# Reordering of the per-quad instruction streams on the Scalar, Vector and Tensor engines in the attention phase

A Trainium2 kernel in raw Bass, reviewed for correctness before it was run.

## The reference

~~~python
import numpy as np
import jax
import jax.numpy as jnp
def _softmax(x, axis=-1):
    return jax.nn.softmax(x, axis=axis)
def _gelu(x):
    return jax.nn.gelu(x, approximate=True)
def _silu(x):
    return jax.nn.silu(x)
def _sigmoid(x):
    return jax.nn.sigmoid(x)
def _layernorm(x, axis=-1, eps=1e-05):
    m = jnp.mean(x, axis=axis, keepdims=True)
    v = jnp.var(x, axis=axis, keepdims=True)
    return (x - m) / jnp.sqrt(v + eps)
def _scatter_add(tgt, idx, src, axis=0):
    return tgt.at[idx].add(src)
def _segment_sum(src, seg, n):
    return jax.ops.segment_sum(src, seg, n)
kernel_name = 'mk_prb_d1_jaxref_r4_4a2708'
def setup_inputs(seed: int=0):
    np.random.seed(seed)
    _w = jnp.asarray
    def _L0_attn_setup():
        import jax, jax.numpy as jnp
        import numpy as np
        B, S, D_MODEL, H, D = (2, 512, 256, 16, 64)
        SCALE = 1.0 / float(np.sqrt(D))
        def _rope(t, c, s):
            d2 = t.shape[-1] // 2
            t1, t2 = (t[..., :d2], t[..., d2:])
            return jnp.concatenate([t1 * c - t2 * s, t1 * s + t2 * c], axis=-1)
        key = jax.random.key(seed)
        ks = jax.random.split(key, 5)
        x = jax.random.normal(ks[0], (B, S, D_MODEL), jnp.float32)
        qkv_w = jax.random.normal(ks[1], (3 * H * D, D_MODEL), jnp.float32) * 0.02
        out_w = jax.random.normal(ks[2], (D_MODEL, H * D), jnp.float32) * 0.02
        bias_p = jax.random.uniform(ks[3], (H, 1, 1), jnp.float32) * 2.0
        bias_a = jax.random.uniform(ks[4], (H, 1, 1), jnp.float32)
        rope_freqs = 10000.0 ** (-jnp.arange(D // 2, dtype=jnp.float32) / (D // 2))
        return {'x': x, 'qkv_w': qkv_w, 'out_w': out_w, 'bias_p': bias_p, 'bias_a': bias_a, 'rope_freqs': rope_freqs}
    _L0_attn_in = _L0_attn_setup()
    def _L0_ffn_setup():
        import jax, jax.numpy as jnp
        import numpy as np
        key = jax.random.key(seed)
        k1, k2, k3, k4 = jax.random.split(key, 4)
        B, T, M = (4, 512, 256)
        E, F = (16, 1024)
        x = jax.random.normal(k1, (B, T, M), dtype=jnp.float32) * 0.02
        Wg = jax.random.normal(k2, (M, E), dtype=jnp.float32) * 0.02
        w1 = jax.random.normal(k3, (E, M, F), dtype=jnp.float32) * 0.02
        w2 = jax.random.normal(k4, (E, F, M), dtype=jnp.float32) * 0.02
        return {'x': x, 'Wg': Wg, 'w1': w1, 'w2': w2}
    _L0_ffn_in = _L0_ffn_setup()
    _d = {'L0_attn_x': _L0_attn_in['x'], 'L0_attn_qkv_w': _L0_attn_in['qkv_w'], 'L0_attn_out_w': _L0_attn_in['out_w'], 'L0_attn_bias_p': _L0_attn_in['bias_p'], 'L0_attn_bias_a': _L0_attn_in['bias_a'], 'L0_attn_rope_freqs': _L0_attn_in['rope_freqs'], 'L0_ffn_Wg': _L0_ffn_in['Wg'], 'L0_ffn_w1': _L0_ffn_in['w1'], 'L0_ffn_w2': _L0_ffn_in['w2']}
    _x0 = _d['L0_attn_x']
    _d['L0_attn_x'] = jax.random.normal(jax.random.fold_in(jax.random.key(seed), 1), (8, 512, 256), dtype=_x0.dtype)
    del _x0
    return _d
def reference(L0_attn_x, L0_attn_qkv_w, L0_attn_out_w, L0_attn_bias_p, L0_attn_bias_a, L0_attn_rope_freqs, L0_ffn_Wg, L0_ffn_w1, L0_ffn_w2):
    def _L0_attn_ref(x, qkv_w, out_w, bias_p, bias_a, rope_freqs):
        import jax, jax.numpy as jnp
        import numpy as np
        B, S, D_MODEL, H, D = (2, 512, 256, 16, 64)
        SCALE = 1.0 / float(np.sqrt(D))
        def _rope(t, c, s):
            d2 = t.shape[-1] // 2
            t1, t2 = (t[..., :d2], t[..., d2:])
            return jnp.concatenate([t1 * c - t2 * s, t1 * s + t2 * c], axis=-1)
        Bb, Ss, _ = x.shape
        qkv = (x @ qkv_w.T).reshape(Bb, Ss, 3, H, D)
        q = qkv[:, :, 0].transpose(0, 2, 1, 3)
        k = qkv[:, :, 1].transpose(0, 2, 1, 3)
        v = qkv[:, :, 2].transpose(0, 2, 1, 3)
        pos = jnp.arange(Ss, dtype=jnp.float32)
        ang = pos[:, None] * rope_freqs[None, :]
        c = jnp.cos(ang)[None, None]
        s = jnp.sin(ang)[None, None]
        q = _rope(q, c, s)
        k = _rope(k, c, s)
        scores = jnp.einsum('bhqd,bhkd->bhqk', q, k) * SCALE
        p = jnp.maximum(bias_p, 0.01)
        a = jnp.maximum(bias_a, 0.01)
        dist = jnp.abs(pos[None, :] - pos[:, None])
        kb = -p * jnp.log1p(a * dist)
        attn = jax.nn.softmax(scores + kb[None], axis=-1)
        out = jnp.einsum('bhqk,bhkd->bhqd', attn, v)
        out = out.transpose(0, 2, 1, 3).reshape(Bb, Ss, H * D)
        return out @ out_w.T
    def _L0_ffn_ref(x, Wg, w1, w2):
        import jax, jax.numpy as jnp
        import numpy as np
        d = x.shape[-1]
        xr = x.reshape(-1, d)
        S = xr.shape[0]
        E = Wg.shape[1]
        C = (S + E - 1) // E
        gate = jax.nn.softmax(xr @ Wg, axis=-1)
        idx = jnp.argmax(gate, axis=1)
        gates_s = jnp.take_along_axis(gate, idx[:, None], axis=1)[:, 0]
        onehot = jax.nn.one_hot(idx, E, dtype=jnp.int32)
        loc = jnp.sum((jnp.cumsum(onehot, axis=0) - 1) * onehot, axis=1)
        valid = loc < C
        loc_pad = jnp.minimum(loc, C)
        dispatched = jnp.zeros((E, C + 1, d), dtype=x.dtype).at[idx, loc_pad].set(xr)
        dispatched = dispatched[:, :C]
        h = jax.nn.relu(jnp.einsum('ecm,emf->ecf', dispatched, w1))
        expert_out = jnp.einsum('ecf,efm->ecm', h, w2)
        gathered = expert_out[idx, jnp.minimum(loc, C - 1)]
        combined = gathered * (gates_s * valid.astype(x.dtype))[:, None]
        return combined.reshape(x.shape)
    x = L0_attn_x
    xn = _layernorm(x, axis=-1)
    x = x + _L0_attn_ref(xn, L0_attn_qkv_w, L0_attn_out_w, L0_attn_bias_p, L0_attn_bias_a, L0_attn_rope_freqs) + _L0_ffn_ref(xn, L0_ffn_Wg, L0_ffn_w1, L0_ffn_w2)
    return x
_drawn_inputs = setup_inputs
def setup_inputs(seed=0):
    import zlib
    import numpy as np
    out = dict(_drawn_inputs(seed))
    spreads = {}
    factors = {'L0_attn_rope_freqs': 64.0,
     'L0_ffn_Wg': 3.836,
     'L0_ffn_w1': 4.492,
     'L0_ffn_w2': 3.725,
     'L0_attn_bias_p': 2.733,
     'L0_attn_bias_a': 3.211}
    for name, (base, spread) in spreads.items():
        noise = np.random.default_rng([zlib.crc32(name.encode()), seed]).standard_normal(out[name].shape)
        drawn = base * np.exp(spread * noise) if base else spread * noise
        out[name] = jnp.asarray(drawn.astype(out[name].dtype))
    for name, factor in factors.items():
        out[name] = (out[name] * factor).astype(out[name].dtype)
    return out
~~~

## The kernel before

This version passed the check below.

Parts that the change does not touch are left out, as marked.

~~~python
from contextlib import ExitStack
import concourse.bass as bass
from concourse import mybir
F32 = mybir.dt.float32
F16 = mybir.dt.float16
I32 = mybir.dt.int32
U32 = mybir.dt.uint32
ALU = mybir.AluOpType
ACT = mybir.ActivationFunctionType
AX_X = mybir.AxisListType.X
P = 128
BANK = 512
NB, S, M = 8, 512, 256
H, D = 16, 64
E, F, C = 16, 1024, 256
TOK = NB * S
NT = TOK // P
TPB = S // P
KT = M // P
NG, HG = 4, 4
SW = S + (TPB - 1) * P
EPS = 1e-5
TWO_PI_PARTS = (6.28125, 0.0019340515136718750, 1.2554228305816650e-06, 3.8192e-10)
INV_TWO_PI = 0.15915494309189535
PI_BELOW = 3.1415925
ROUND = 12582912.0
P_SCALE = 16384.0
PAIRS = NG * HG * TPB // 2
EARLY_SCATTERS = 24
FILLS = 6
# ... lines 31 to 46 left out
def layer(nc, x, qkv_w, out_w, bias_p, bias_a, rope_freqs, wg, w1, w2, out):
    x_tiles = x.rearrange("b (t p) m -> p (b t) m", p=P)
    xt_dram = nc.dram_tensor("xt_dram", (NB, P, 2 * KT * S), F16, kind="Internal").ap()
    slots_dram = nc.dram_tensor("slots_dram", (E * C, M), F32, kind="Internal").ap()
    expert_dram = nc.dram_tensor("expert_dram", (E * C, M), F32, kind="Internal").ap()
    source_dram = nc.dram_tensor("source_dram", (NB, P, TPB), U32, kind="Internal").ap()
    gate_dram = nc.dram_tensor("gate_dram", (NB, P, TPB), F32, kind="Internal").ap()
    with ExitStack() as whole:
        def keep(name, shape, dt=F32):
            return whole.enter_context(nc.sbuf_tensor(name, shape, dt))
        def sem(name):
            return whole.enter_context(nc.semaphore(name))
# ... lines 59 to 72 left out
        with ExitStack() as early:
            raw = early.enter_context(nc.sbuf_tensor("raw", [P, 2, 2, 2048], F32))
            xa = early.enter_context(nc.sbuf_tensor("xa", [P, NT, M], F32))
            scatter_to = early.enter_context(nc.sbuf_tensor("scatter_to", [P, NT], U32))
# ... lines 77 to 95 left out
def prepare(nc, sem, x_tiles, qkv_w, out_w, bias_p, bias_a, rope_freqs, wg, w1, w2, xt_dram, slots_dram,
            source_dram, gate_dram, ident, wt, wot, cos, sin, scale, inverse, score_scale, y_scale, coef,
            slope, strips, raw, xa, scatter_to, scattered, ld_we):
    GROUPS = 4
    GT = NT // GROUPS
    with ExitStack() as ctx:
        def sb(name, shape, dt=F32):
            return ctx.enter_context(nc.sbuf_tensor(name, shape, dt))
# ... lines 104 to 133 left out
        psx = [ctx.enter_context(nc.psum_tensor(f"psx{i}", [P, KT, S], F32)) for i in range(2)]
        psw = [ctx.enter_context(nc.psum_tensor(f"psw{i}", [P, BANK], F32)) for i in range(2)]
        psg = ctx.enter_context(nc.psum_tensor("psg", [P, BANK], F32))
        psn = ctx.enter_context(nc.psum_tensor("psn", [P, BANK], F32))
# ... lines 138 to 154 left out
        NW = 3 * H * D // P * KT // 4
        NWO = H * D // P // 2
# ... lines 157 to 444 left out
def experts(nc, sem, w1, w2, slots_dram, expert_dram, ident, raw, xa, scatter_to, scattered, ld_w, xt_dram, xcur, x_loaded):
    FT = F // P
    CT = C // P
    SCALING = 10
    with ExitStack() as ctx:
        def sb(name, shape, dt=F32):
            return ctx.enter_context(nc.sbuf_tensor(name, shape, dt))
# ... lines 452 to 468 left out
        psd = ctx.enter_context(nc.psum_tensor("psd", [P, KT, C], F32))
        psh = [ctx.enter_context(nc.psum_tensor(f"psh{i}", [P, BANK], F32)) for i in range(4)]
        pso = [ctx.enter_context(nc.psum_tensor(f"pso{i}", [P, CT, M], F32)) for i in range(2)]
        psn = ctx.enter_context(nc.psum_tensor("psn_e", [P, BANK], F32))
# ... lines 473 to 631 left out
        def _(pe):
            PARTS = ((0, 0), (0, 1), (1, 0))
# ... lines 634 to 691 left out
def attention(nc, sem, x, out, xt_dram, xcur, x_loaded, expert_dram, source_dram, gate_dram, ident, wt, wot, cos, sin,
              score_scale, y_scale, strips):
    with ExitStack() as ctx:
        def sb(name, shape, dt=F32):
            return ctx.enter_context(nc.sbuf_tensor(name, shape, dt))
# ... lines 697 to 711 left out
        yacc = sb("yacc", [P, TPB, M])
        res = sb("res", [P, TPB, M])
        got = sb("got", [P, 2, M])
        source = sb("source", [P, TPB], U32)
        gate = sb("gate_now", [P, TPB])
        proj0 = prob[:, 0:2]
        prod0 = pt_pe[:].rearrange("p r a q k c -> p (r a q k c)").bitcast(F32).rearrange("p (i s) -> p i s", i=4)
        ps_s = [ctx.enter_context(nc.psum_tensor(f"ps_s{i}", [P, BANK], F32)) for i in range(HG)]
        ps_t = ctx.enter_context(nc.psum_tensor("ps_t", [P, 2, BANK], F32))
        ps_o = ctx.enter_context(nc.psum_tensor("ps_o", [P, BANK], F32))
        ps_x = ctx.enter_context(nc.psum_tensor("ps_x", [P, BANK], F32))
        chain = sem("chain_c")
        residual_loaded, y_stored = sem("residual_loaded"), sem("y_stored")
        routes_loaded = sem("routes_loaded")
        gathered = sem("gathered")
        weighted, combined = sem("weighted"), sem("combined")
        scored = sem("scored")
        negated = sem("negated")
        exp_done = sem("exp_done")
        turned, turned_hi, turned_lo = sem("turned"), sem("turned_hi"), sem("turned_lo")
        prob_hi, prob_lo = sem("prob_hi"), sem("prob_lo")
        turned_by_dma = [sem(f"turned_by_dma{r}") for r in range(2)]
        pv_done = sem("pv_done")
        ctx_read = sem("ctx_read")
        ctx_hi, ctx_lo, ctx_turned = sem("ctx_hi"), sem("ctx_lo"), sem("ctx_turned")
        filled, x_free = sem("filled"), sem("x_free")
        val_hi = sem("val_hi")
        turned_parts = sem("rotations")
        parts_hi, parts_lo = sem("parts_hi"), sem("parts_lo")
        FIRST_FILLS = [(F, "qk", i) for F in range(2) for i in range(4)] + [(F, "v", i) for F in range(2) for i in range(2)]
        POSITIONS = (("qk", 0), ("qk", 1), ("v", 0), ("v", 1), ("qk", 2), ("qk", 3), ("y", 0), ("y", 1))
        QUADS = NG * TPB
        def fills_before(b, l):
            n = 2 * FILLS + PAIRS * b + l
            n = n - (min(max(l - 6, 0), 2) if b == 0 else 2)
            if b == NB - 1:
                n -= sum(m // 8 >= 2 and m % 8 < FILLS for m in range(l))
            return n
        def y_fills(b, j):
            return fills_before(b, 8 * j + 8)
        def wait(eng, s, v):
            if v > 0:
                eng.wait_ge(s, v)
        def ahead(b, j):
            return None if b == NB - 1 and j >= 2 else 4 * b + j + 2
        def fill_at(b, l):
            j, k = divmod(l, 8)
            what, i = POSITIONS[k]
            if what == "y":
                return (what, i, None) if b or j else None
            return (what, i, ahead(b, j)) if ahead(b, j) else None
        def over_quads(quad):
            for n in range(NB * QUADS):
                quad(n, *divmod(n, QUADS))
        block = ctx.enter_context(nc.Block())
        @block.sync
        def _(sp):
            def turn_probs(n):
                wait(sp, pv_done, 2 * (n - 1))
                sp.wait_ge(prob_lo, n + 1)
                sp.dma_start_transpose(pt_dma[:, n % 2].rearrange("p a q k c -> p (a q k) c"),
                                       prob_parts[:, n % 2].rearrange("p a q s -> p (a q s)")).then_inc(turned_by_dma[n % 2], 16)
            def turn_context(group):
                wait(sp, filled, y_fills(*divmod(group, NG)))
                sp.wait_ge(ctx_lo, 2 * group + 2)
                sp.dma_start_transpose(ot[:].rearrange("p a t k c -> p (a t k) c"),
                                       ctx_parts[:].rearrange("p a t c -> p (a t c)")).then_inc(ctx_turned, 16)
            def load_x(b):
                sp.dma_start(xcur[:].rearrange("p h k s -> p (h k s)"), xt_dram[b]).then_inc(x_loaded, 16)
            def load_routes(b):
                wait(sp, combined, 2 * b)
                sp.dma_start(source[:], source_dram[b]).then_inc(routes_loaded, 16)
                sp.dma_start(gate[:], gate_dram[b]).then_inc(routes_loaded, 16)
            def quad(n, b, q):
                if n >= 6 and n % 4 == 2:
                    turn_context(n // 4 - 1)
                if q == 5 and b < NB - 1:
                    load_routes(b + 1)
                if q == 7 and b < NB - 1:
                    sp.wait_ge(filled, fills_before(b, 14))
                    load_x(b + 1)
                if n:
                    turn_probs(n - 1)
            load_routes(0)
            over_quads(quad)
            turn_probs(NB * QUADS - 1)
            turn_context(NB * NG - 1)
            sp.wait_ge(x_free, fills_before(NB - 1, PAIRS) + 2)
            sp.dma_start(out[NB - 1].rearrange("(t p) m -> p t m", p=P), yacc[:]).then_inc(y_stored, 16)
            sp.wait_ge(y_stored, 16 * NB)
        @block.gpsimd
        def _(pool):
            def rotate(F, w, fills):
                done = 6 * (2 * F + w)
                pool.wait_ge(x_free, fills)
                wait(pool, turned_parts, done)
                wait(pool, parts_lo, 2 * F + w)
                for half, (first, second, op) in enumerate(((cos, sin, ALU.subtract), (sin, cos, ALU.add))):
                    nc.gpsimd.tensor_tensor(rot[:, half, :], proj[:, w, 0, :], first[:], ALU.mult).then_inc(turned_parts, 1)
                    wait(pool, turned_parts, done + 3 * half)
                    nc.gpsimd.tensor_tensor(prod[:], proj[:, w, 1, :], second[:], ALU.mult).then_inc(turned_parts, 1)
                    pool.wait_ge(turned_parts, done + 3 * half + 2)
                    nc.gpsimd.tensor_tensor(rot[:, half, :], rot[:, half, :], prod[:], op).then_inc(turned_parts, 1)
            def high(F, w):
                done = 6 * (2 * F + w)
                pool.wait_ge(turned_parts, done + 6)
                wait(pool, scored, 16 * (F - 2))
                nc.gpsimd.tensor_copy(parts[:, F % 3, w, 0], rot[:]).then_inc(parts_hi, 1)
            def low(F, w):
                pool.wait_ge(parts_hi, 2 * F + w + 1)
                nc.gpsimd.tensor_tensor(parts[:, F % 3, w, 1], rot[:], parts[:, F % 3, w, 0], ALU.subtract).then_inc(parts_lo, 1)
            def gather(b, half):
                if half == 0:
                    pool.wait_ge(routes_loaded, 32 * b + 32)
                wait(pool, combined, 2 * b + half)
                for i in range(2):
                    nc.gpsimd.indirect_dma_start(
                        got[:, i, :], None, expert_dram[:, :],
                        bass.IndirectOffsetOnAxis(ap=source[:, 2 * half + i:2 * half + i + 1], axis=0),
                        bounds_check=E * C - 1, oob_is_err=False).then_inc(gathered, 16)
            def combine(b, half):
                pool.wait_ge(gathered, 64 * b + 32 * half + 32)
                pool.wait_ge(residual_loaded, 16 * b + 16)
                two = slice(2 * half, 2 * half + 2)
                nc.gpsimd.tensor_tensor(got[:], got[:], gate[:, two].unsqueeze(2).to_broadcast([P, 2, M]), ALU.mult).then_inc(weighted, 1)
                pool.wait_ge(weighted, 2 * b + half + 1)
                nc.gpsimd.tensor_tensor(res[:, two, :], res[:, two, :], got[:], ALU.add).then_inc(combined, 1)
            gather(0, 0)
            rotate(1, 0, FIRST_FILLS.index((1, "qk", 1)) + 1)
            low(1, 0)
            rotate(1, 1, FIRST_FILLS.index((1, "qk", 3)) + 1)
            low(1, 1)
            combine(0, 0)
            gather(0, 1)
            for b in range(NB):
                for j in range(NG):
                    F = ahead(b, j)
                    if F:
                        rotate(F, 0, fills_before(b, 8 * j) + 2)
                        high(F, 0)
                        low(F, 0)
                    if b == 0 and j == 0:
                        combine(0, 1)
                    if b < NB - 1 and j:
                        if j > 1:
                            combine(b + 1, j - 2)
                        if j < 3:
                            gather(b + 1, j - 1)
                    if F:
                        rotate(F, 1, fills_before(b, 8 * j) + 6)
                        high(F, 1)
                        low(F, 1)
        @block.scalar
        def _(act):
            def read_qk(F, i, fill, to):
                w = i // 2
                act.wait_ge(filled, fill + 1)
                if F >= 2:
                    wait(act, turned_parts, 6 * (2 * F - 2 + w) + 5)
                nc.scalar.copy(to[:, w, i % 2, :], ps_x[:]).then_inc(x_free, 1)
            def read_val(F, i, fill):
                act.wait_ge(filled, fill + 1)
                nc.scalar.copy(val[0][:, F % 4, 2 * i:2 * i + 2, :], ps_x[:].rearrange("p (t n) -> p t n", t=2)).then_inc(val_hi, 1)
            def read_fill(b, l):
                kind = fill_at(b, l)
                if kind and kind[0] == "qk":
                    read_qk(kind[2], kind[1], fills_before(b, l), proj)
                elif kind and kind[0] == "v":
                    read_val(kind[2], kind[1], fills_before(b, l))
            def first_high(w):
                act.wait_ge(turned_parts, 6 * w + 6)
                nc.scalar.copy(parts[:, 0, w, 0], rot[:]).then_inc(parts_hi, 1)
            def first_high_of_next(w):
                act.wait_ge(turned_parts, 12 + 6 * w + 6)
                nc.scalar.copy(parts[:, 1, w, 0], rot[:]).then_inc(parts_hi, 1)
            def turned_high(n):
                act.wait_ge(turned, n + 1)
                wait(act, pv_done, 2 * (n - 1))
                nc.scalar.activation(pt_pe[:, n % 2, 0].rearrange("p q k c -> p q (k c)"), ps_t[:],
                                     ACT.Copy, scale=P_SCALE).then_inc(turned_hi, 1)
            def prob_high(n):
                act.wait_ge(exp_done, 4 * n + 4)
                wait(act, turned_by_dma[n % 2], 16 * (n // 2))
                nc.scalar.activation(prob_parts[:, n % 2, 0], prob[:, (2 * n + 1) % 3], ACT.Copy, scale=P_SCALE).then_inc(prob_hi, 1)
            def exponentials(n, u):
                s, q = 2 * n + u // 2, u % 2
                act.wait_ge(negated, 4 * n + u + 1)
                at = 4 * (n % 2) + u
                nc.scalar.activation(prob[:, s % 3, q, :], prob[:, s % 3, q, :], ACT.Exp,
                                     bias=neg_max[:, 2 * (s % 3) + q:2 * (s % 3) + q + 1], scale=-1.0,
                                     accum_out=sums[:, n // 2 % 2, at:at + 1]).then_inc(exp_done, 1)
            def context_hi(unit):
                two = slice(2 * (unit % 2), 2 * (unit % 2) + 2)
                act.wait_ge(ctx_read, unit + 1)
                if unit % 2 == 0:
                    wait(act, ctx_turned, 8 * unit)
                nc.scalar.activation(ctx_parts[:, 0, two].rearrange("p t c -> p (t c)"), ctxt[:], ACT.Copy,
                                     scale=1.0 / P_SCALE).then_inc(ctx_hi, 1)
            def load_residual(b):
                act.dma_start(res[:], x[b].rearrange("(t p) m -> p t m", p=P)).then_inc(residual_loaded, 16)
            def quad(n, b, q):
                if n:
                    turned_high(n - 1)
                read_fill(b, 2 * q)
                exponentials(n, 0)
                exponentials(n, 1)
                exponentials(n, 2)
                exponentials(n, 3)
                read_fill(b, 2 * q + 1)
                prob_high(n)
                if n % 2 and n >= 3:
                    context_hi(n // 2 - 1)
                if q == 4 and b:
                    act.wait_ge(x_free, fills_before(b, 8))
                    act.dma_start(out[b - 1].rearrange("(t p) m -> p t m", p=P), yacc[:]).then_inc(y_stored, 16)
                if q == 8 and b < NB - 1:
                    act.wait_ge(x_free, fills_before(b, 16))
                    load_residual(b + 1)
            def first_fills(F, what, which):
                for i in which:
                    fill = FIRST_FILLS.index((F, what, i))
                    if what == "qk":
                        read_qk(F, i, fill, (proj0, proj)[F])
                    else:
                        read_val(F, i, fill)
            load_residual(0)
            first_fills(0, "qk", range(4))
            first_fills(1, "qk", (0, 1))
            first_high(0)
            first_fills(1, "qk", (2, 3))
            first_high(1)
            first_fills(0, "v", range(2))
            first_fills(1, "v", range(2))
            first_high_of_next(0)
            first_high_of_next(1)
            over_quads(quad)
            turned_high(NB * QUADS - 1)
            context_hi(NB * QUADS // 2 - 1)
        @block.vector
        def _(dve):
            def read_val(F, i):
                dve.wait_ge(val_hi, 2 * F + i + 1)
                nc.vector.tensor_tensor(val[1][:, F % 4, 2 * i:2 * i + 2, :], ps_x[:].rearrange("p (t n) -> p t n", t=2),
                                        val[0][:, F % 4, 2 * i:2 * i + 2, :], ALU.subtract).then_inc(x_free, 1)
            def read_y(b, l, i, fill):
                dve.wait_ge(filled, fill + 1)
                part = yacc[:, 2 * i:2 * i + 2, :].rearrange("p t m -> p (t m)")
                so_far = part
                if l // 8 == 1:
                    dve.wait_ge(combined, 2 * b + 2)
                    wait(dve, y_stored, 16 * b)
                    so_far = res[:, 2 * i:2 * i + 2, :].rearrange("p t m -> p (t m)")
                nc.vector.scalar_tensor_tensor(out=part, in0=ps_x[:], scalar=y_scale[:, 0:1], in1=so_far,
                                               op0=ALU.mult, op1=ALU.add).then_inc(x_free, 1)
            def read_fill(b, l):
                kind = fill_at(b, l)
                if kind and kind[0] == "v":
                    read_val(kind[2], kind[1])
                elif kind and kind[0] == "y":
                    read_y(b, l, kind[1], fills_before(b, l))
            def negate(n, j, t, u):
                s, q = 2 * n + u // 2, u % 2
                start = SW - S - t * P
                dve.wait_ge(scored, 4 * n + u + 1)
                if q == 0 and s >= 3:
                    if s % 2:
                        dve.wait_ge(turned, (s - 3) // 2 + 1)
                    else:
                        dve.wait_ge(prob_lo, (s - 3) // 2 + 1)
                i = 2 * (s % 3) + q
                nc.vector.tensor_tensor_reduce(prob[:, s % 3, q, :], ps_s[u][:], strips[:, HG * j + u, start:start + S],
                                               score_scale[:, 0:1], 3.0e38, ALU.add, ALU.min,
                                               neg_max[:, i:i + 1]).then_inc(negated, 1)
            def pair_low(n):
                dve.wait_ge(turned_hi, n + 1)
                nc.vector.scalar_tensor_tensor(out=pt_pe[:, n % 2, 1].rearrange("p q k c -> p q (k c)"), in0=ps_t[:],
                                               scalar=P_SCALE, in1=pt_pe[:, n % 2, 0].rearrange("p q k c -> p q (k c)"),
                                               op0=ALU.mult, op1=ALU.subtract).then_inc(turned_lo, 1)
            def prob_low(n):
                dve.wait_ge(prob_hi, n + 1)
                nc.vector.scalar_tensor_tensor(out=prob_parts[:, n % 2, 1], in0=prob[:, (2 * n + 1) % 3], scalar=P_SCALE,
                                               in1=prob_parts[:, n % 2, 0], op0=ALU.mult, op1=ALU.subtract).then_inc(prob_lo, 1)
            def read_context(unit):
                dve.wait_ge(pv_done, 4 * unit + 4)
                nc.vector.reciprocal(rsum[:], sums[:, unit % 2, :]).then_inc(chain, 1)
                dve.wait_ge(chain, unit + 1)
                nc.vector.tensor_tensor(ctxt[:].rearrange("p (i d) -> p i d", d=D), ps_o[:].rearrange("p (i d) -> p i d", d=D),
                                        rsum[:].unsqueeze(2).to_broadcast([P, 8, D]), ALU.mult).then_inc(ctx_read, 1)
            def context_lo(unit):
                two = slice(2 * (unit % 2), 2 * (unit % 2) + 2)
                dve.wait_ge(ctx_hi, unit + 1)
                nc.vector.scalar_tensor_tensor(out=ctx_parts[:, 1, two].rearrange("p t c -> p (t c)"), in0=ctxt[:],
                                               scalar=1.0 / P_SCALE, in1=ctx_parts[:, 0, two].rearrange("p t c -> p (t c)"),
                                               op0=ALU.mult, op1=ALU.subtract).then_inc(ctx_lo, 1)
            def quad(n, b, q):
                j, t = divmod(q, TPB)
                if q:
                    read_fill(b, 2 * q - 1)
                elif b:
                    read_fill(b - 1, PAIRS - 1)
                negate(n, j, t, 0)
                if n % 2 == 0 and n >= 4:
                    context_lo(n // 2 - 2)
                negate(n, j, t, 1)
                negate(n, j, t, 2)
                negate(n, j, t, 3)
                read_fill(b, 2 * q)
                if n:
                    prob_low(n - 1)
                if n:
                    pair_low(n - 1)
                if n % 2 and n >= 3:
                    read_context(n // 2 - 1)
            def turn_first(w):
                dve.wait_ge(x_free, 2 * w + 2)
                if w:
                    dve.wait_ge(parts_lo, 1)
                for i, (half, table) in enumerate(((0, cos), (1, sin), (0, sin), (1, cos))):
                    nc.vector.tensor_tensor(prod0[:, i, :], proj0[:, w, half, :], table[:], ALU.mult).then_inc(turned_parts, 1)
                dve.wait_ge(turned_parts, 6 * w + 4)
                nc.vector.tensor_tensor(rot[:, 0, :], prod0[:, 0, :], prod0[:, 1, :], ALU.subtract).then_inc(turned_parts, 1)
                nc.vector.tensor_tensor(rot[:, 1, :], prod0[:, 2, :], prod0[:, 3, :], ALU.add).then_inc(turned_parts, 1)
            for w in range(2):
                turn_first(w)
                dve.wait_ge(parts_hi, w + 1)
                nc.vector.tensor_tensor(parts[:, 0, w, 1], rot[:], parts[:, 0, w, 0], ALU.subtract).then_inc(parts_lo, 1)
            for F in range(2):
                for i in range(2):
                    read_val(F, i)
            over_quads(quad)
            read_fill(NB - 1, PAIRS - 1)
            pair_low(NB * QUADS - 1)
            context_lo(NB * QUADS // 2 - 2)
            prob_low(NB * QUADS - 1)
            read_context(NB * QUADS // 2 - 1)
            context_lo(NB * QUADS // 2 - 1)
            for i in range(2):
                read_y(NB - 1, 0, i, fills_before(NB - 1, PAIRS) + i)
        @block.tensor
        def _(pe):
            PARTS = ((0, 0), (0, 1), (1, 0))
            def fill(kind, b, l, fill):
                what, k, F = kind
                wait(pe, x_free, fill)
                if what == "qk":
                    c = k // 2 * H * D + F % NG * HG * D + k % 2 * P
                    m = 0
                    for kt in range(KT):
                        for a, x in PARTS:
                            last = nc.tensor.matmul(ps_x[:], wt[a][:, kt, c:c + P], xcur[:, x, kt, :],
                                                    start=(m == 0), stop=(m == 3 * KT - 1))
                            m += 1
                elif what == "v":
                    c = 2 * H * D + F % NG * HG * D
                    for i in range(2):
                        t = (2 * k + i) * P
                        m = 0
                        for kt in range(KT):
                            for x, a in PARTS:
                                last = nc.tensor.matmul(ps_x[:, i * M:(i + 1) * M], xcur[:, x, kt, t:t + P],
                                                        wt[a][:, kt, c:c + HG * D], start=(m == 0), stop=(m == 3 * KT - 1))
                                m += 1
                else:
                    g = (l // 8 - 1) % 4
                    for i in range(2):
                        m = 0
                        for kt in range(2):
                            for x, a in PARTS:
                                last = nc.tensor.matmul(ps_x[:, i * M:(i + 1) * M], ot[:, x, 2 * k + i, kt, :],
                                                        wot[a][:, 2 * g + kt, :], start=(m == 0), stop=(m == 5))
                                m += 1
                last.then_inc(filled, 1)
            def fill_for(b, l):
                kind = fill_at(b, l)
                if not kind:
                    return
                if l == 16:
                    pe.wait_ge(x_loaded, 16 * b + 32)
                if l % 8 == FILLS:
                    pe.wait_ge(ctx_turned, 16 * (NG * b + l // 8))
                fill(kind, b, l, fills_before(b, l))
            def scores(n, t):
                F = n // TPB
                if t == 0:
                    pe.wait_ge(parts_lo, 2 * F + 2)
                passes = [(f, a, c) for f in range(2) for a, c in PARTS]
                for i, (f, a, c) in enumerate(passes):
                    for h in range(HG):
                        rows = slice(32 * h, 32 * h + 32)
                        if i == 0:
                            wait(pe, negated, 4 * (n - 1) + h + 1)
                        last = nc.tensor.matmul(ps_s[h][:], parts[rows, F % 3, 0, a, f, t * P:(t + 1) * P],
                                                parts[rows, F % 3, 1, c, f, :], start=(i == 0), stop=(i == 5))
                        if i == 5:
                            last.then_inc(scored, 1)
            def transposes(n):
                wait(pe, turned_lo, n)
                for q in range(2):
                    pe.wait_ge(exp_done, 4 * n + q + 1)
                    for kt in range(TPB):
                        last = nc.tensor.transpose(ps_t[:, q, kt * P:(kt + 1) * P],
                                                   prob[:, 2 * n % 3, q, kt * P:(kt + 1) * P], ident[:])
                last.then_inc(turned, 1)
            def values(n, pair):
                if n % 2 == 0 and pair == 0:
                    wait(pe, ctx_read, n // 2)
                if pair == 0:
                    pe.wait_ge(turned_lo, n + 1)
                else:
                    pe.wait_ge(turned_by_dma[n % 2], 16 * (n // 2 + 1))
                pt = (pt_pe, pt_dma)[pair]
                g = n // TPB % 4
                for q in range(2):
                    u = 2 * pair + q
                    c = (4 * (n % 2) + u) * D
                    m = 0
                    for kt in range(TPB):
                        for x, a in PARTS:
                            last = nc.tensor.matmul(ps_o[:, c:c + D], pt[:, n % 2, x, q, kt, :],
                                                    val[a][:, g, kt, u * D:(u + 1) * D], start=(m == 0), stop=(m == 3 * TPB - 1))
                            m += 1
                last.then_inc(pv_done, 1)
            def quad(n, b, q):
                scores(n, q % TPB)
                if n:
                    transposes(n - 1)
                fill_for(b, 2 * q)
                if n >= 2:
                    values(n - 2, 0)
                if n >= 2:
                    values(n - 2, 1)
                fill_for(b, 2 * q + 1)
            pe.wait_ge(x_loaded, 16)
            for i, (F, what, k) in enumerate(FIRST_FILLS):
                fill((what, k, F), 0, 0, i)
            over_quads(quad)
            last = NB * QUADS - 1
            transposes(last)
            for n in (last - 1, last):
                values(n, 0)
                values(n, 1)
            pe.wait_ge(ctx_turned, 16 * NG * NB)
            for k in range(2):
                fill(("y", k, None), NB - 1, 0, fills_before(NB - 1, PAIRS) + k)
_INS = ['L0_attn_x', 'L0_attn_qkv_w', 'L0_attn_out_w', 'L0_attn_bias_p', 'L0_attn_bias_a', 'L0_attn_rope_freqs',
        'L0_ffn_Wg', 'L0_ffn_w1', 'L0_ffn_w2']
_OUTS = [((8, 512, 256), 'float32')]
def kernel(**inputs):
    import numpy as _np
    import concourse.bacc as _bacc
    from concourse import mybir as _mybir
    from concourse.bass_utils import run_bass_kernel_spmd as _run
    nc = _bacc.Bacc("TRN2", target_bir_lowering=False, num_devices=1)
    arrays, args = {}, []
    for name in _INS:
        a = _np.ascontiguousarray(inputs[name])
        arrays[f"in_{name}_dram"] = a
        args.append(nc.dram_tensor(f"in_{name}_dram", a.shape, _mybir.dt.from_np(a.dtype), kind="ExternalInput").ap())
    for i, (shape, dtype) in enumerate(_OUTS):
        dt = _mybir.dt.from_np(_np.dtype(dtype))
        args.append(nc.dram_tensor(f"out_{i}_dram", shape, dt, kind="ExternalOutput").ap())
    layer(nc, *args)
    r = _run(nc, [arrays], core_ids=[0])
    got = tuple(r.results[0][f"out_{i}_dram"] for i in range(len(_OUTS)))
    return got[0]
~~~

## The change

The change reorders work inside each attention quad so that the engines wait less on each other. The Scalar engine starts the first exponential before it evacuates the previous transposes, and splits the context before the probabilities. The Vector engine splits the previous probabilities between the score reductions, so the DMA transpose can start earlier. The Tensor engine takes the DMA-turned pair of the value product before the pair it transposed itself. The arithmetic and the set of instructions stay the same.

~~~diff
--- before.py
+++ after.py
@@ -909,19 +909,19 @@
                                      scale=1.0 / P_SCALE).then_inc(ctx_hi, 1)
             def load_residual(b):
                 act.dma_start(res[:], x[b].rearrange("(t p) m -> p t m", p=P)).then_inc(residual_loaded, 16)
             def quad(n, b, q):
+                exponentials(n, 0)
                 if n:
                     turned_high(n - 1)
                 read_fill(b, 2 * q)
-                exponentials(n, 0)
                 exponentials(n, 1)
                 exponentials(n, 2)
                 exponentials(n, 3)
                 read_fill(b, 2 * q + 1)
-                prob_high(n)
                 if n % 2 and n >= 3:
                     context_hi(n // 2 - 1)
+                prob_high(n)
                 if q == 4 and b:
                     act.wait_ge(x_free, fills_before(b, 8))
                     act.dma_start(out[b - 1].rearrange("(t p) m -> p t m", p=P), yacc[:]).then_inc(y_stored, 16)
                 if q == 8 and b < NB - 1:
@@ -1009,16 +1009,16 @@
                     read_fill(b, 2 * q - 1)
                 elif b:
                     read_fill(b - 1, PAIRS - 1)
                 negate(n, j, t, 0)
+                negate(n, j, t, 1)
                 if n % 2 == 0 and n >= 4:
                     context_lo(n // 2 - 2)
-                negate(n, j, t, 1)
-                negate(n, j, t, 2)
-                negate(n, j, t, 3)
-                read_fill(b, 2 * q)
                 if n:
                     prob_low(n - 1)
+                negate(n, j, t, 2)
+                read_fill(b, 2 * q)
+                negate(n, j, t, 3)
                 if n:
                     pair_low(n - 1)
                 if n % 2 and n >= 3:
                     read_context(n // 2 - 1)
@@ -1136,11 +1136,11 @@
                 if n:
                     transposes(n - 1)
                 fill_for(b, 2 * q)
                 if n >= 2:
+                    values(n - 2, 1)
+                if n >= 2:
                     values(n - 2, 0)
-                if n >= 2:
-                    values(n - 2, 1)
                 fill_for(b, 2 * q + 1)
             pe.wait_ge(x_loaded, 16)
             for i, (F, what, k) in enumerate(FIRST_FILLS):
                 fill((what, k, F), 0, 0, i)
~~~

## The check

The check is the build for the chip, then a run in the instruction-level simulator with its race detector on. The run must end, and the outputs must be finite and agree with the reference within bounds. The ways it can end:

A. it passes
B. a data race: two accesses to the same memory (SBUF, PSUM or DRAM) that nothing orders, a PSUM bank conflict among them
C. a semaphore race: a wait that different increments can meet, or an increment or clear that is not ordered with a wait and can change what the wait sees
D. deadlock or hang: instructions wait on each other for ever, whether the build finds the cycle, the simulator stops, or the run times out
E. NaN or inf turns up in an output or on the way
F. wrong values: finite, but they differ from the reference by more than the check allows
G. a read of memory that was never written or still holds another tile's data, or an access out of bounds
H. the build refuses the kernel: no space, an operand or instruction that the hardware rules do not allow, or a check of the builder such as low-precision accumulation
I. the chip stops the program with an error

## The review, before the run

**`ps_o`, the value-product bank (highest risk).** PE writes it in `values`. DVE reads the whole bank in `read_context(unit)`, whose `tensor_tensor` increments `ctx_read`. The only direct guard against overwriting is `if n % 2 == 0 and pair == 0: wait(pe, ctx_read, n // 2)`. It sits on pair 0, which used to run first and so also covered pair 1. Now `values(n - 2, 1)` runs first. On an even quad its matmuls into columns 128..255 precede the `ctx_read` wait.

An indirect order might still exist, so quad n=4 needs tracing.
- `values(2, 1)` must follow `read_context(0)`, the last step of DVE quad 3.
- `scores(4)` waits for `negated` up to 16. Those increments come from DVE quad 3, before `read_context(0)`.
- `transposes(3)` waits for `turned_lo` 3, which is `pair_low(2)`, also before it in DVE order. It also waits for `exp_done` 14, and ACT reaches that before `context_hi(0)`.
- `fill_for(0, 8)` waits for `x_free` 18, that is 12 first fills plus l=0..5. For b=0, j=0 the two "y" fills do not exist, so the 18th increment is ACT's `read_qk` of l=5 in quad 2.
- `turned_by_dma[0]` at 32 needs `turn_probs(2)`, hence `prob_lo` 3 and `pv_done` 2. Both precede `read_context(0)`.

None of these implies `ctx_read` 1, so the PE write and the DVE read are unordered.

In most later even quads the first fill hides this. It waits on `x_free` from DVE's `read_fill(b, 2 * q - 1)`, which follows `read_context` in DVE program order. In the last batch `ahead` returns None for j>=2, so at n=120, 122, 124 and 126 `fill_for(b, 2 * q)` returns without waiting. At n=120, `values(118, 1)` has only `parts_lo` 62, `negated`, `turned_lo` 119, `exp_done` and the DMA count. All can be met before `read_context(58)` has read.

The timing probably favours the read, because eight transposes run after `turned_lo`. No semaphore enforces it. The Trainium skill's PSUM page says a PE write and a DVE read of one bank and quadrant must be kept apart by a semaphore, and that hardware does not arbitrate.

**`pv_done` counts.** Waiters use 2*(n-1) and 4*unit+4. Both are even totals that need both pairs of a quad, so swapping the pairs is safe. `pt_pe` and `pt_dma` reuse stays covered.

**`prob` and `neg_max`.** `negate(n, 0)` waits for `prob_lo` n-1, issued in DVE quad n-1. `negate(n, 2)` waits for `turned` n, from `transposes(n-1)`, which precedes PE's first fill. Three slots suffice.

**`prob_parts`.** `prob_high` still waits on `turned_by_dma`, and `prob_low` follows `prob_hi`. Safe.

**`sums`.** DVE has waited on `chain` for the reciprocal before the next quad's `negated` releases ACT. Safe.

**`ctxt` and `ctx_parts`.** `context_lo` for a unit still precedes the next `read_context`. `context_hi` still waits on `ctx_read` and `ctx_turned`. Safe.

**Deadlock.**
- ACT now blocks on `negated` 4n+1 before `turned_high(n-1)`. Reaching `negate(n, 0)` needs `scores(n)`, the previous odd fill and `prob_low(n-2)`, none of which needs ACT quad n.
- `prob_low(n-1)` before `negate(n, 2)` needs `prob_high(n-1)`, from ACT quad n-1.
- `context_hi` before `prob_high(n)` needs `read_context` of DVE quad n. That needs `values(n-2, *)` and `turned_high(n-1)`, not `prob_high(n)`.
- The DVE `read_fill(b, 2 * q)` before `negate(n, 3)` needs PE's first fill and, for "v", ACT's earlier read. There is no cycle.

**Shapes, dtypes, space, numerics.** No operand changes. Each value group starts and stops separately, so pair order does not change the sums.

**Least trust:** `values(n - 2, 1)` on even quads, first at n=4 against `read_context(0)`.

A 7%, B 84%, C 1%, D 2%, E 1%, F 3%, G 1%, H 0%, I 1%.

Forecast: B

## The result

The version failed with a data race.

~~~text
PsumBankConflict: PSUM bank conflict (core 0): PE WRITE(ps_o) and the earlier DVE READ(ps_o) both use PSUM bank 6, partitions 0-31, and nothing orders them: the earlier instruction is DVE instruction #612 and engine PE is only synchronized with DVE instructions through #610. Two engines may not access one 2048-byte PSUM bank within the same 32-partition quadrant at the same time, reads included and whether or not their bytes overlap (here partitions 0-127 on DVE and 0-127 on PE): the bank is one single-ported RAM per partition and the hardware does not arbitrate. On trn2 the NEFF runs to completion and NRT reports TRAINIUM_NC_ERROR_TYPE_PSUM_COLLISION (NRT_EXEC_COMPLETED_WITH_ERR, code 1004), a colliding read can return corrupted data and a colliding Activation or DVE write is mostly dropped; measured for every pairing of a PE write, an Activation read or write and a DVE read or write in one block, clean across quadrants and across banks. Order the two with a semaphore wait, or put them on different banks. (neuron-cc's scheduler fences such pairs, in a pass concourse does not run; Tile serializes the accesses to each PSUM bank.)
Prior Instruction I-8470 : DVE TensorTensor wait:S[chain_c]>=1 out=[dt.float32@ctxt_set:[[512, 128], [1, 512]]] in=[dt.float32@ps_o_set:[[512, 128], [1, 512]], dt.float32@rsum_set:[[8, 128], [1, 8], [0, 64]]] op=AluOpType.mult  update:S[ctx_read]++1
Current Instruction I-11318 :  PE Matmult wait:S[turned_by_dma0]>=32 out=[dt.float32@ps_o_set+128:[[512, 128], [1, 64]]] in=[dt.float16@val_hi_set+128:[[4096, 128], [1, 64]], dt.float16@pt_dma_set:[[4096, 128], [1, 128]]] start_tensor_calc=True stop_tensor_calc=False tile_size=(128, 128) tile_position=(0, 0) 
~~~

## The repair

A later version passed the same check. Against the failing version:

~~~diff
--- before.py
+++ after.py
@@ -1107,19 +1107,19 @@
             def transposes(n):
                 wait(pe, turned_lo, n)
                 for q in range(2):
                     pe.wait_ge(exp_done, 4 * n + q + 1)
                     for kt in range(TPB):
                         last = nc.tensor.transpose(ps_t[:, q, kt * P:(kt + 1) * P],
                                                    prob[:, 2 * n % 3, q, kt * P:(kt + 1) * P], ident[:])
                 last.then_inc(turned, 1)
             def values(n, pair):
-                if n % 2 == 0 and pair == 0:
+                if n % 2 == 0:
                     wait(pe, ctx_read, n // 2)
                 if pair == 0:
                     pe.wait_ge(turned_lo, n + 1)
                 else:
                     pe.wait_ge(turned_by_dma[n % 2], 16 * (n // 2 + 1))
                 pt = (pt_pe, pt_dma)[pair]
                 g = n // TPB % 4
                 for q in range(2):
                     u = 2 * pair + q
~~~

## Why

**Fault.** `ps_o` fills one PSUM bank. PE writes it in `values`, and DVE reads all of it in `read_context`, whose `tensor_tensor` increments `ctx_read`. The one direct guard for reuse by the next unit was `if n % 2 == 0 and pair == 0:` with `wait(pe, ctx_read, n // 2)`. While `values(n - 2, 0)` ran first, PE program order carried that wait over pair 1. The change calls `values(n - 2, 1)` first, so on even quads pair 1 writes before the wait is reached.

**The message, worked out.**
- The DVE read waits `chain_c` >= 1. `read_context(unit)` waits `unit + 1`, so this is `read_context(0)`, the last step of DVE quad 3.
- The PE matmul waits `turned_by_dma0` >= 32. From `16 * (n // 2 + 1)` with even n, n is 2, so this is `values(2, 1)`, called in quad 4.
- Its output starts at `ps_o` + 128. With u = 2, `c = (4 * (n % 2) + u) * D` gives 128. It is the first matmul of pair 1.

**Why no other wait helps at quad 4.**
- `scores(4)` needs `negated` 16 and `transposes(3)` needs `turned_lo` 3. Both are raised in DVE quad 3 before `read_context(0)`. `scores(4)` also needs `parts_lo` 4, which Pool raises before its main loop, and `transposes(3)` needs `exp_done` 14, which ACT raises in quad 3 before `context_hi(0)`.
- The DMA count of 32 needs `prob_lo` 3 and `pv_done` 2, which are also earlier.
- `fill_for(0, 8)` needs `x_free` 18. `fills_before(0, 8)` is 12 + 8 - 2, because the two "y" fills of the first group do not exist. The last of those increments does not depend on `read_context(0)` either.

The tool reports PE synchronized through DVE #610 and the read as #612. If waits carry no number of their own, #611 is the reciprocal and #610 is `pair_low(2)`, the instruction behind `turned_lo` 3. That numbering is inferred.

More than bank sharing is at stake. Columns 128 to 255 still hold the pair-1 results of quad 0, part of unit 0, which the DVE reads, and the first matmul of the new group overwrites its columns.

**Repair.** The only changed line drops `and pair == 0`. `values(2, 1)` then waits for `ctx_read` 1, so the read is complete before the first write. The second wait, in pair 0, is already met by then. Odd n needs none, because it follows the even n of the same unit in PE order.

This cures the fault: the order is enforced by the increment on the reading instruction itself. It does not add a cycle. `read_context(0)` needs `pv_done` 4, which PE raises in quads 2 and 3, and the repaired version passed the whole check.

**Not involved.** The repair keeps every reordering on the Scalar and Vector engines, and keeps pair 1 first on PE. So those moves are not faults by themselves; only the place of the guard was wrong.

**Not settled.** The message names one conflict only. By the code, quads 120, 122, 124 and 126 had the same gap, since `fill_at` gives no qk or v fill there; not run separately. Other even quads from 6 on are ordered through `x_free` from a DVE read that follows `read_context`. The message also does not show whether the two accesses would have overlapped in time, only that nothing orders them.

## On a chip

Yes, if the accesses overlap: the Trainium skill's PSUM page says a PE write and a DVE read in one bank and quadrant raise a collision error (status 1004) with mostly wrong read data, and that hardware does not stall either side. Even without a collision in the same cycle, an early matmul would replace values that `read_context` has yet to read, which follows from the code. Whether the timing on a chip would bring them together is not shown.

## The review in hindsight

The review was right, down to the trip: it named `values(2, 1)` at n=4 against `read_context(0)`. The deciding step was noticing that the `ctx_read` wait hung on `pair == 0` and had covered pair 1 only by program order. It then did not stop at the missing direct wait. It took the remaining PE waits of quad 4 before that write, all but `parts_lo` 4 in `scores(4)`, and placed the last increment of each before `read_context(0)` in DVE order, or off that chain altogether.

The count of `fills_before(0, 8)` as 18 was the sharp point. At most other even quads the first fill would have supplied the order by accident, and only the missing "y" fills of the first group expose quad 4. Its remark that timing probably favours the read was rightly kept apart from the verdict, since the detector asks for an order and not for luck.

## What to carry to other kernels

When calls are reordered within one engine, look for waits that sit under a condition such as "first of the pair": they guard every later call only by program order, and the guard must move with whichever call now comes first. Then trace the first trip on which the buffer is reused and the last trips of the loop, because the waits that order other trips by accident may be absent there. For PSUM, a write from PE and a read from DVE need an enforced order over the whole bank and quadrant, not only over the same columns.
